# A change to a kernel

A Trainium2 kernel in raw Bass. Each change is traced through the code before it is run; then its result is given, and at the end why.

## The inputs

From the reference program:

~~~python
kernel_name = 'mk_adaln_d1_jaxref_r4_f33fa8'
_drawn_inputs = setup_inputs
def setup_inputs(seed: int=0):
    np.random.seed(seed)
    _w = jnp.asarray
    def _L0_attn_setup():
        import jax, jax.numpy as jnp
        import numpy as np
        B, T, C, H = (4, 1024, 512, 16)
        Dh = C // H
        def _feature_map(x):
            return jax.nn.elu(x) + 1.0
        key = jax.random.key(seed)
        ks = jax.random.split(key, 7)
        s = 0.02
        return {'x': jax.random.normal(ks[0], (B, T, C), dtype=jnp.float32), 'cos': jax.random.uniform(ks[1], (T, Dh), dtype=jnp.float32), 'sin': jax.random.uniform(ks[2], (T, Dh), dtype=jnp.float32), 'Wq': jax.random.normal(ks[3], (C, C), dtype=jnp.float32) * s, 'Wk': jax.random.normal(ks[4], (C, C), dtype=jnp.float32) * s, 'Wv': jax.random.normal(ks[5], (C, C), dtype=jnp.float32) * s, 'Wo': jax.random.normal(ks[6], (C, C), dtype=jnp.float32) * s}
    _L0_attn_in = _L0_attn_setup()
    def _L0_ffn_setup():
        import jax, jax.numpy as jnp
        import numpy as np
        IN_F, OUT_F = (512, 512)
        N_EXPERTS, RANK, TOP_K = (8, 128, 2)
        key = jax.random.key(seed)
        k_x, k_r, k_a, k_b = jax.random.split(key, 4)
        hidden_states = jax.random.normal(k_x, (4, 1024, IN_F), dtype=jnp.float32)
        router_w = jax.random.normal(k_r, (IN_F, N_EXPERTS), dtype=jnp.float32) * IN_F ** (-0.5)
        Wa = jax.random.normal(k_a, (N_EXPERTS, IN_F, RANK), dtype=jnp.float32) * IN_F ** (-0.5)
        Wb = jax.random.normal(k_b, (N_EXPERTS, RANK, OUT_F), dtype=jnp.float32) * RANK ** (-0.5)
        return {'hidden_states': hidden_states, 'router_w': router_w, 'Wa': Wa, 'Wb': Wb}
    _L0_ffn_in = _L0_ffn_setup()
    _L0_c = _w((lambda *s: np.random.randn(*s).astype(np.float32) * 0.05)(2, 512))
    _L0_wmod = _w((lambda *s: np.random.randn(*s).astype(np.float32) * 0.05)(512, 6 * 512) * 512 ** (-0.5))
    _d = {'L0_attn_x': _L0_attn_in['x'], 'L0_attn_cos': _L0_attn_in['cos'], 'L0_attn_sin': _L0_attn_in['sin'], 'L0_attn_Wq': _L0_attn_in['Wq'], 'L0_attn_Wk': _L0_attn_in['Wk'], 'L0_attn_Wv': _L0_attn_in['Wv'], 'L0_attn_Wo': _L0_attn_in['Wo'], 'L0_ffn_router_w': _L0_ffn_in['router_w'], 'L0_ffn_Wa': _L0_ffn_in['Wa'], 'L0_ffn_Wb': _L0_ffn_in['Wb'], 'L0_c': _L0_c, 'L0_wmod': _L0_wmod}
    _x0 = _d['L0_attn_x']
    _d['L0_attn_x'] = jax.random.normal(jax.random.fold_in(jax.random.key(seed), 1), (2, 1024, 512), dtype=_x0.dtype)
    del _x0
    return _d
def setup_inputs(seed=0):
    import zlib
    import numpy as np
    out = dict(_drawn_inputs(seed))
    spreads = {}
    factors = {'L0_attn_Wq': 8.0, 'L0_attn_Wk': 8.0, 'L0_attn_Wv': 6.904, 'L0_attn_Wo': 7.57}
    for name, (base, spread) in spreads.items():
        noise = np.random.default_rng([zlib.crc32(name.encode()), seed]).standard_normal(out[name].shape)
        drawn = base * np.exp(spread * noise) if base else spread * noise
        out[name] = jnp.asarray(drawn.astype(out[name].dtype))
    for name, factor in factors.items():
        out[name] = (out[name] * factor).astype(out[name].dtype)
    return out
~~~

## The kernel

This version passes the check below. Parts that the changes do not touch are left out, as marked.

~~~python
from contextlib import ExitStack
import concourse.bass as bass
from concourse import mybir
ALU = mybir.AluOpType
ACT = mybir.ActivationFunctionType
AX = mybir.AxisListType
F32 = mybir.dt.float32
F32R = mybir.dt.float32r
U32 = mybir.dt.uint32
P = 128
LN_EPS = 1e-5
DEN_EPS = 1e-6
# ... lines 13 to 15 left out
CA, SA, SB, CB, GA, GB = range(6)
IN_WMOD = [1, 0, 3, 4, 2, 5]
Q, K, V = range(3)
def adaln_block(nc, x, c_cols, wq, wk, wv, wo, router, wa, wb, wmod, out):
    TOK, C = x.shape
    B = c_cols.shape[2]
    E, R, _ = wb.shape
    KC = C // P
    NT = TOK // P
    TB = NT // B
    DH = 32
    H = C // DH
    NB = E * R // C
# ... lines 29 to 35 left out
    ROW = C * 4
    WQKV_AT = BASE
    WO_AT = WQKV_AT + 2 * 3 * KC * ROW
    XQ_AT = WO_AT + KC * ROW
    U_AT = XQ_AT + NT * ROW
    WA_AT = U_AT + 2 * B * KC * ROW
    MODS_AT = WA_AT + 2 * KC * NB * ROW
    STAGE_AT = MODS_AT + 6 * B * ROW
    SMALL_AT = STAGE_AT + 13 * ROW
    def at(name, shape, dt, offset):
        return nc.alloc_sbuf_tensor_at(name, shape, dt, offset=offset)
    w_hi = at("w_hi", [P, 3, KC, C], F32R, WQKV_AT)
    w_lo = at("w_lo", [P, 3, KC, C], F32R, WQKV_AT + 3 * KC * ROW)
    ROWLEN = C + 2
    G = 2
    TG = NT // G
    CAP = TG * P
    BLOCKS = 2 * TG + E - 1
# ... lines 54 to 60 stand in the diff
        block_end[0] += -(-n * width * 4 // 32) * 32
        return t
    x_blk = block_row("x_blk", XBLK, ROWLEN)
    wa_blk = block_row("wa_blk", WBLK, KC * R)
# ... lines 65 to 74 stand in the diff
    m_hi = at("m_hi", [P, B, KC, C], F32R, U_AT)
    m_lo = at("m_lo", [P, B, KC, C], F32R, U_AT + B * KC * ROW)
    wa_f = at("wa_f", [P, KC, E * R], F32, WA_AT + KC * NB * ROW)
    ROWS = 3
    rows = at("rows", [P, ROWS, 2, ROWLEN], F32, WA_AT)
    h2T = at("h2T", [P, C], F32, WA_AT + 2 * ROWS * ROWLEN * 4 + 16)
    wmod_raw = at("wmod_raw", [P, 6, KC, C], F32, U_AT)
    raw = at("w_raw", [P, 3, KC, C], F32, WQKV_AT + 3 * KC * ROW)
    mods = at("mods", [P, 6, B, C], F32, MODS_AT)
    def stage(name, n, dt=F32, rows=1, shape=None):
        return at(name, shape or [P, rows * C], dt, STAGE_AT + n * ROW)
# ... lines 86 to 107 left out
    def small(name, shape, dt=F32):
        n = 1
        for d in shape[1:]:
            n *= d
        t = at(name, shape, dt, small_end[0])
        small_end[0] += -(-n * 4 // 32) * 32
        return t
# ... lines 115 to 147 left out
    counting = small("counting", [P, 32], U32)
# ... lines 149 to 151 left out
    base_u = small("base_u", [P, G * E], U32)
    base_row = small("base_row", [P, G, E])
    cum_init = small("cum_init", [P, G, E])
    token_no = small("token_no", [P, 2, NT], U32)
    own = small("own", [P, 2, E])
# ... lines 157 to 163 stand in the diff
    ex_end = small("ex_end", [P, E])
    blk_expert_f = small("blk_expert_f", [P, BLOCKS])
# ... lines 166 to 169 left out
    blk_expert = small("blk_expert", [P, NBLK], U32)
    blk_row = small("blk_row", [P, NBLK], U32)
    blk_mask = small("blk_mask", [P, NBLK], U32)
    blk_to = small("blk_to", [P, NBLK], U32)
    slots = nc.dram_tensor("slots", [G * E * CAP, ROWLEN], F32, kind="Internal").ap()
    wa_by = nc.dram_tensor("wa_by", [E * P, KC * R], F32, kind="Internal").ap()
    parts = nc.dram_tensor("parts", [2 * TOK, C], F32, kind="Internal").ap()
    parts_t = parts.rearrange("(n p) c -> p n c", p=P)
    with ExitStack() as ctx:
# ... lines 179 to 187 left out
        def sem(name):
            return ctx.enter_context(nc.semaphore(name))
        c_in, wo_in, router_in, wa_in, wb_in = (sem(s) for s in ("c_in", "wo_in", "router_in", "wa_in", "wb_in"))
# ... lines 191 to 200 left out
        gate_step, gates_ready, wo_gated = sem("gate_step"), sem("gates_ready"), sem("wo_gated")
# ... lines 202 to 213 left out
        attn_mm, x1_ready = sem("attn_mm"), sem("x1_ready")
# ... lines 215 to 217 left out
            sem(s) for s in ("logit_mm", "logits_ready", "top2_step", "gap_ready", "ratio_ready"))
        own_ready, pos_mm, picked_ready, slot_ready, cum_ready = (
# ... lines 220 to 226 stand in the diff
        blk_in = [sem(f"blk_in{n}") for n in range(XBLK)]
        blk_out = [sem(f"blk_out{n}") for n in range(YBLK)]
        wa_copied = sem("wa_copied")
# ... lines 230 to 236 stand in the diff
        sp_passed, pool_passed, dve_passed, act_passed, pe_passed = (
            sem(s) for s in ("sp_passed", "pool_passed", "dve_passed", "act_passed", "pe_passed"))
# ... lines 239 to 251 left out
        TABLE = 15
# ... lines 253 to 259 stand in the diff
            for r, s in enumerate(sems):
# ... lines 261 to 266 stand in the diff
        block = ctx.enter_context(nc.Block())
        @block.sync
        def _(sp):
            def load_wmod(n):
                j = IN_WMOD[n]
                return sp.dma_start(wmod_raw[:, n, :, :], chunked(wmod[:, cols(j, C)]))
            def load_wo(b):
                return sp.dma_start(wo_f[:], chunked(wo)).then_inc(wo_in, 16)
            sp.dma_start(c_sb[:], c_cols).then_inc(c_in, 16)
            for n, arrived in ((CA, ca_in), (SA, sa_in)):
                for g in range(2):
                    k = slice(g * KC // 2, (g + 1) * KC // 2)
                    sp.dma_start(wmod_raw[:, n, k, :], chunked(wmod[:, cols(IN_WMOD[n], C)])[:, k, :]).then_inc(arrived[g], 16)
            sp.dma_start(xq[:, 0, :], x_t[:, 0, :]).then_inc(x_in[0], 16)
            for j, w in ((K, wk), (V, wv), (Q, wq)):
                sp.dma_start(raw[:, j, :, :], chunked(w)).then_inc(w_in[j], 16)
                if j == V:
                    sp.dma_start(xq[:, 1, :], x_t[:, 1, :]).then_inc(x_in[1], 16)
            load_wmod(SB).then_inc(sb_in, 16)
            sp.dma_start(xq[:, 2:TB, :], x_t[:, 2:TB, :]).then_inc(x_in[2], 16)
            for n in (CB, GA, GB):
                load_wmod(n).then_inc(wmod_in, 16)
            load_wo(0)
# ... lines 290 to 303 stand in the diff
                sp.wait_ge(qz_ready, n + 1)
                wait(sp, x1_ready, n - 1)
                sp.dma_start(xq[:, n, :], x_t[:, n, :]).then_inc(x_again[n % 2], 16)
            def store(n):
                sp.wait_ge(out_ready, n + 1)
                sp.dma_start(out_t[:, n, :], xq[:, n, :]).then_inc(out_done, 16)
            def load_block(s):
                if s % BLOCKS == 0:
                    g = s // BLOCKS
                    sp.wait_ge(tables_ready, g + 1)
                    in_all(sp, scattered, TG * (g + 1), 32)
                if s >= XBLK:
                    sp.wait_ge(xT_mm, s - XBLK + 1)
                    sp.wait_ge(to_ready, s - XBLK + 1)
                    sp.wait_ge(y_ready, s - XBLK + 1)
                first = sp.value_load(blk_row[0:1, s:s + 1], min_val=0, max_val=G * E * CAP - P)
                sp.dma_start(x_blk[:, s % XBLK, :], slots[bass.ds(first, P), :]).then_inc(blk_in[s % XBLK], 16)
            def load_wa(s):
                if s == 0:
                    sp.wait_ge(wa_sorted, 16 * KC)
                if s >= WBLK:
                    sp.wait_ge(up_mm, s - WBLK + 1)
                e = sp.value_load(blk_expert[0:1, s:s + 1], min_val=0, max_val=E - 1)
                sp.dma_start(wa_blk[:, s % WBLK, :], wa_by[bass.ds(e * P, P), :]).then_inc(wa_blk_in[s % WBLK], 16)
            def load_ahead(s):
# ... lines 329 to 334 left out
                if (s + 3) // BLOCKS == g:
# ... lines 336 to 348 stand in the diff
            sp.dma_start(wb_f[:].rearrange("p (e c) -> p e c", c=C), wb.rearrange("e r c -> r e c")).then_inc(wb_in, 16)
            for i in range(TB - 1, NT + 1):
                a, b, c = SLOT_BATCHES.get(i, NO_SLOTS)
                if a is not None:
                    load_ahead(a)
                if i + 1 < NT:
                    reload_x(i + 1)
# ... lines 356 to 373 stand in the diff
        @block.gpsimd
        def _(pool):
            nc.gpsimd.memset(ident[:], 1.0).then_inc(const_step, 1)
            pool.wait_ge(const_step, 1)
            nc.gpsimd.affine_select(out=ident[:], in_=ident[:], compare_op=ALU.is_equal, fill=0.0, base=0,
# ... lines 379 to 381 left out
            def routing_constants():
                nc.gpsimd.affine_select(out=before_it[:], in_=ones[:], compare_op=ALU.is_gt, fill=0.0, base=0,
                                        pattern=[[1, P]], channel_multiplier=-1).then_inc(route_consts, 1)
                nc.gpsimd.iota(counting[:], pattern=[[1, 32]], base=0, channel_multiplier=0).then_inc(route_step, 1)
                nc.gpsimd.iota(base_u[:], pattern=[[CAP, G * E]], base=0, channel_multiplier=0).then_inc(route_step, 1)
# ... lines 387 to 395 left out
                nc.gpsimd.tensor_scalar(steps_128[:], count_f[:, 0:E], float(P), None, ALU.mult).then_inc(route_consts, 1)
# ... lines 397 to 400 left out
            def inverse_std(m):
                pool.wait_ge(stats_ready, m + 1)
                wait_apart(pool, pool_passed, h_ready, m)
                nc.gpsimd.tensor_scalar(var_eps[:], mean_var[:, 1:2], LN_EPS, None, ALU.add).then_inc(var_ready, 1)
                pool.wait_ge(var_ready, m + 1)
                nc.gpsimd.tensor_tensor(rstd[:], var_eps[:], minus_half[:], ALU.pow).then_inc(rstd_ready, 1)
            def inverse_std_2(n):
                pool.wait_ge(stats2_ready, n + 1)
                wait(pool, h2_ready, n)
                nc.gpsimd.tensor_scalar(var_eps_2[:], mean_var_2[:, 1:2], LN_EPS, None, ALU.add).then_inc(var2_ready, 1)
# ... lines 411 to 413 left out
            def add_k(i, first):
# ... lines 415 to 417 left out
                    nc.gpsimd.tensor_copy(k_acc[:], k_sb[:]).then_inc(k_added, 1)
# ... lines 419 to 429 stand in the diff
                                        ALU.subtract).then_inc(mod_lo_ready, 1)
            for b in range(B):
                i = b * TB
                inverse_std(i + 1)
                if b == 0:
# ... lines 435 to 438 left out
                    with pool.Fori(2, GA + 1) as t:
# ... lines 440 to 443 left out
                    inverse_std(GA + 2)
                    for t in (GA, GA + 1):
# ... lines 446 to 448 left out
                    routing_constants()
# ... lines 450 to 457 stand in the diff
                wait_apart(pool, pool_passed, logits_ready, n)
                nc.gpsimd.tensor_scalar(sq_floor[:], sq_sum[:], NORM_FLOOR * NORM_FLOOR, None, ALU.max).then_inc(sq_floored, 1)
# ... lines 460 to 474 stand in the diff
                pool.wait_ge(to_ready, s + 1)
                nc.gpsimd.indirect_dma_start(
                    out=parts[:, :], out_offset=bass.IndirectOffsetOnAxis(ap=blk_to[:, s:s + 1], axis=0),
# ... lines 478 to 486 stand in the diff
            def step(i):
                a, b, c = SLOT_BATCHES.get(i, NO_SLOTS)
                t = i + TB + 1
# ... lines 490 to 498 stand in the diff
                    if s is not None:
# ... lines 500 to 506 stand in the diff
            for i in range(NT + 1):
                step(i)
# ... lines 509 to 517 stand in the diff
            act.wait_ge(c_in, 16)
# ... lines 519 to 522 left out
            def spread_mod(u, bank, n, b):
                wait_apart(act, act_passed, mod_mm, u + 1)
                nc.scalar.activation(mods[:, n, b, :], bank[:], ACT.Identity,
                                     bias=mod_bias[:, bass.ds(n, 1)]).then_inc(mod_ready, 1)
# ... lines 527 to 562 left out
            def tile(i, row=None, k_done=False, d=None):
# ... lines 564 to 568 left out
                if d is not None:
# ... lines 570 to 572 left out
                if d is not None:
                    split_mod(d, 0)
                if d is not None:
                    split_mod(d + 1, 1)
                phi_parts_q(i)
            def sum_k_out(b):
# ... lines 579 to 584 stand in the diff
                    nc.scalar.activation(m_hi[:, b, j, :], m_ps[b][j][:], ACT.Copy).then_inc(m_hi_ready, 1)
# ... lines 586 to 588 left out
            act.wait_ge(wmod_in, 16 * 3)
# ... lines 590 to 595 stand in the diff
            phi_parts_k(TB)
            split_m(0)
            def split_qz(n):
                act.wait_ge(qz_transposed, n + 1)
                wait(act, attn_mm, n)
                nc.scalar.activation(qzT_hi[:], t_ps[:], ACT.Copy).then_inc(qzT_hi_ready, 1)
# ... lines 602 to 605 left out
            def square_sum(n):
                act.wait_ge(h2_ready, n + 1)
                wait(act, norm_ready, n)
                if n >= ROWS:
                    act.wait_ge(scattered[n % ROWS], 32 * (n // ROWS))
                nc.scalar.activation(rows[:, n % ROWS, 1, 0:C], rows[:, n % ROWS, 0, 0:C], ACT.Square, accum_out=sq_sum[:]).then_inc(sq_ready, 1)
            def copy_row(n):
                act.wait_ge(sq_ready, n + 1)
                nc.scalar.activation(rows[:, n % ROWS, 1, 0:C], rows[:, n % ROWS, 0, 0:C], ACT.Copy).then_inc(row_copied, 1)
# ... lines 615 to 625 left out
            def weigh_y(s):
# ... lines 627 to 629 left out
                if s >= YBLK:
# ... lines 631 to 636 stand in the diff
                if (s + 1) % BLOCKS:
# ... lines 638 to 641 left out
            def step(i):
# ... lines 643 to 646 left out
                if t < NT:
# ... lines 648 to 657 stand in the diff
                    split_m(1)
                if b is not None:
# ... lines 660 to 670 left out
                if c is not None:
# ... lines 672 to 674 left out
            split_qz(0)
            phi_parts_q(TB)
            for i in range(NT + 1):
                step(i)
# ... lines 679 to 687 stand in the diff
            dve.wait_ge(const_ready, 1)
# ... lines 689 to 701 left out
            nc.vector.tensor_scalar(exp_c[:], exp_c[:], 1.0, None, ALU.add).then_inc(silu_step, 1)
# ... lines 703 to 705 left out
            nc.vector.tensor_tensor(silu_c[:], exp_c[:], c_sb[:], ALU.mult).then_inc(silu_ready, 1)
            dve.wait_ge(silu_ready, 1)
            nc.vector.tensor_tensor(silu_wide[:], ones[:].unsqueeze(1).broadcast_to((P, KC, P)),
                                    silu_c[:, :, 1].unsqueeze(2).broadcast_to((P, KC, P)), ALU.mult).then_inc(silu_wide_ready, 1)
# ... lines 710 to 782 left out
            def phi_k(i):
# ... lines 784 to 786 left out
                nc.vector.scalar_tensor_tensor(out=k_sb[:], in0=exp_k[:], scalar=1.0, in1=relu_k[:],
                                               op0=ALU.min, op1=ALU.add).then_inc(k_ready, 1)
            def phi_q(i):
                dve.wait_ge(q_parts, i + 1)
                nc.vector.scalar_tensor_tensor(out=xq[:, i, :], in0=exp_q[:], scalar=1.0, in1=relu_q[:],
                                               op0=ALU.min, op1=ALU.add).then_inc(q_ready, 1)
            def tile(i, b, d=None, row=None, gates=None):
                next_norm(i + 1, b)
                if gates is not None:
                    dve.wait_ge(mod_ready, B * (gates + GA + 1))
                    floor_gate(B * gates, gates + GA, 0)
                phi_k(i)
                if row is not None:
                    mod_sums(d, row, range(B))
                if gates is not None:
# ... lines 802 to 807 stand in the diff
                nc.vector.tensor_tensor(kv_sb[:].rearrange("p (j e) -> p j e", e=P),
                                        kv_ps[:].rearrange("p (j e) -> p j e", e=P),
                                        head_mask[:].unsqueeze(1).broadcast_to((P, KC, P)),
                                        ALU.mult).then_inc(kv_ready, 1)
# ... lines 812 to 824 left out
                tile(t, 0, B * t, t + 1)
# ... lines 826 to 831 stand in the diff
            rest_of_m(0)
            phi_k(TB)
            def normalise_q(n):
                ksum = mods[:, CA, n // TB, :]
                wait(dve, q_ksum_ready, n)
                nc.vector.tensor_tensor(q_ksum[:], xq[:, n, :], ksum, ALU.mult).then_inc(q_ksum_ready, 1)
                dve.wait_ge(q_ksum_ready, n + 1)
                nc.vector.tensor_reduce(den[:], q_ksum[:].rearrange("p (h d) -> p h d", d=DH), AX.X,
                                        ALU.add).then_inc(den_step, 1)
                dve.wait_ge(den_step, 3 * n + 1)
                nc.vector.tensor_scalar(den_eps[:], den[:], DEN_EPS, None, ALU.add).then_inc(den_step, 1)
# ... lines 843 to 846 left out
                nc.vector.tensor_tensor(qz[:].rearrange("p (h d) -> p h d", d=DH),
                                        xq[:, n, :].rearrange("p (h d) -> p h d", d=DH),
                                        z[:].unsqueeze(2).broadcast_to((P, H, DH)), ALU.mult).then_inc(qz_ready, 1)
# ... lines 850 to 852 left out
            def add_attention(n):
                dve.wait_ge(attn_mm, n + 1)
                dve.wait_ge(x_again[n % 2], rounds(n, 2))
                nc.vector.tensor_tensor(xq[:, n, :], xq[:, n, :], attn_ps[:], ALU.add).then_inc(x1_ready, 1)
                dve.wait_ge(x1_ready, n + 1)
            def modulate_2(n):
                b = n // TB
                if n >= ROWS:
                    dve.wait_ge(scattered[n % ROWS], 32 * (n // ROWS))
                nc.vector.scalar_tensor_tensor(out=rows[:, n % ROWS, 0, 0:C], in0=xq[:, n, :], scalar=mean_var_2[:, 0:1],
                                               in1=mods[:, CB, b, :], op0=ALU.subtract, op1=ALU.mult).then_inc(h2_scaled, 1)
# ... lines 864 to 867 left out
            def choose(n):
# ... lines 869 to 871 left out
                nc.vector.tensor_scalar(logits[:], logit_ps, inv_norm[:, 0:1], None, ALU.mult).then_inc(logits_ready, 1)
# ... lines 873 to 880 left out
                nc.vector.tensor_tensor(own[:], expert_no[:].unsqueeze(1).broadcast_to((P, 2, E)),
                                        top_at_f[:].unsqueeze(2).broadcast_to((P, 2, E)), ALU.is_equal).then_inc(own_ready, 1)
                dve.wait_ge(own_ready, 2 * n + 1)
                nc.vector.tensor_tensor(own_sum[:], own[:, 0, :], own[:, 1, :], ALU.add).then_inc(own_ready, 1)
            def end_rows(n):
                dve.wait_ge(ratio_ready, n + 1)
                nc.vector.tensor_scalar(ratio_1[:], ratio[:], 1.0, None, ALU.add).then_inc(weight_step, 1)
                nc.vector.tensor_copy(rows[:, n % ROWS, :, C:C + 1].bitcast(U32), token_no[:, :, n:n + 1])
                dve.wait_ge(weight_step, 2 * n + 1)
                nc.vector.reciprocal(rows[:, n % ROWS, 0, C + 1:C + 2], ratio_1[:]).then_inc(weight_step, 1)
                dve.wait_ge(weight_step, 2 * n + 2)
                nc.vector.tensor_tensor(rows[:, n % ROWS, 1, C + 1:C + 2], ratio[:], rows[:, n % ROWS, 0, C + 1:C + 2],
                                        ALU.mult).then_inc(row_ends_ready, 1)
            def find_slots(n):
                g = n // TG
                dve.wait_ge(pos_mm, n + 1)
                nc.vector.tensor_tensor(picked[:], own[:], pos_ps.unsqueeze(1).broadcast_to((P, 2, E)),
                                        ALU.mult).then_inc(picked_ready, 1)
                nc.vector.tensor_tensor(cum[:], cum[:], own_sum[:], ALU.add).then_inc(cum_ready, 1)
# ... lines 900 to 906 stand in the diff
                blocks = (P, BLOCKS, E)
                dve.wait_ge(total_mm, g + 1)
                nc.vector.tensor_tensor(ex_count[:], total_ps, base_row[:, g, :], ALU.subtract).then_inc(table_step, 1)
                if g + 1 < G:
                    nc.vector.tensor_copy(cum[:], cum_init[:, g + 1, :]).then_inc(cum_ready, 1)
                dve.wait_ge(table_step, first + 1)
                nc.vector.tensor_tensor(ex_more[:], ex_count[:].unsqueeze(2).broadcast_to((P, E, E)),
                                        steps_128[:].unsqueeze(1).broadcast_to((P, E, E)), ALU.is_gt).then_inc(table_step, 1)
                dve.wait_ge(table_step, first + 2)
                nc.vector.tensor_reduce(ex_blocks[:], ex_more[:], AX.X, ALU.add).then_inc(table_step, 1)
                dve.wait_ge(table_step, first + 3)
                nc.vector.tensor_tensor_scan(ex_end[:], ones[:, 0:E], ex_blocks[:], 0.0, ALU.mult, ALU.add).then_inc(table_step, 1)
                dve.wait_ge(table_step, first + 4)
                nc.vector.tensor_tensor(ex_le[:], ex_end[:].unsqueeze(1).broadcast_to(blocks),
                                        count_f[:, 0:BLOCKS].unsqueeze(2).broadcast_to(blocks), ALU.is_le).then_inc(table_step, 1)
                dve.wait_ge(table_step, first + 5)
                nc.vector.tensor_reduce(blk_expert_f[:], ex_le[:], AX.X, ALU.add).then_inc(table_step, 1)
                nc.vector.tensor_tensor(ex_start[:], ex_end[:].unsqueeze(1).broadcast_to(blocks), ex_le[:],
                                        ALU.mult).then_inc(table_step, 1)
                dve.wait_ge(table_step, first + 7)
                nc.vector.tensor_reduce(blk_first[:], ex_start[:], AX.X, ALU.max).then_inc(table_step, 1)
                nc.vector.tensor_tensor(ex_own[:], blk_expert_f[:].unsqueeze(2).broadcast_to(blocks),
                                        expert_no[:].unsqueeze(1).broadcast_to(blocks), ALU.is_equal).then_inc(table_step, 1)
                dve.wait_ge(table_step, first + 9)
                nc.vector.tensor_tensor(blk_off[:], count_f[:, 0:BLOCKS], blk_first[:], ALU.subtract).then_inc(table_step, 1)
                nc.vector.tensor_tensor(ex_own[:], ex_own[:], ex_count[:].unsqueeze(1).broadcast_to(blocks),
                                        ALU.mult).then_inc(table_step, 1)
                nc.vector.tensor_scalar(blk_expert_f[:], blk_expert_f[:], float(E - 1), None, ALU.min).then_inc(table_step, 1)
                dve.wait_ge(table_step, first + 12)
                nc.vector.tensor_scalar(blk_off[:], blk_off[:], float(P), float(CAP - P), ALU.mult, ALU.min).then_inc(table_step, 1)
                nc.vector.tensor_reduce(blk_left[:], ex_own[:], AX.X, ALU.add).then_inc(table_step, 1)
                nc.vector.tensor_copy(blk_expert[:, here], blk_expert_f[:])
                dve.wait_ge(table_step, first + 14)
                nc.vector.scalar_tensor_tensor(out=blk_row_f[:], in0=blk_expert_f[:], scalar=float(CAP), in1=blk_off[:],
                                               op0=ALU.mult, op1=ALU.add).then_inc(table_step, 1)
                nc.vector.tensor_tensor(blk_left[:], blk_left[:], blk_off[:], ALU.subtract).then_inc(tables_left, 1)
                dve.wait_ge(table_step, first + TABLE)
                dve.wait_ge(tables_left, g + 1)
                nc.vector.tensor_scalar(blk_mask[:, here], blk_left[:], row_no[:, 0:1], None, ALU.is_gt)
                nc.vector.tensor_scalar(blk_row[:, here], blk_row_f[:], float(g * E * CAP), None, ALU.add).then_inc(tables_ready, 1)
            def find_rows_to(s):
                dve.wait_ge(blk_in[s % XBLK], rounds(s, XBLK))
                dve.wait_ge(tables_ready, s // BLOCKS + 1)
                nc.vector.copy_predicated(blk_to[:, s:s + 1], blk_mask[:, s:s + 1],
                                          x_blk[:, s % XBLK, C:C + 1].bitcast(U32)).then_inc(to_ready, 1)
            def copy_wa(s):
                if s >= WBLK:
                    dve.wait_ge(up_mm, s - WBLK + 1)
                dve.wait_ge(tables_ready, s // BLOCKS + 1)
                e = dve.value_load(blk_expert[0:1, s:s + 1], min_val=0, max_val=E - 1)
                nc.vector.tensor_copy(wa_blk[:, s % WBLK, :].rearrange("p (k r) -> p k r", r=R),
                                      wa_f[:, :, bass.ds(e * R, R)]).then_inc(wa_copied, 1)
            def gate_y(s):
                dve.wait_ge(y_mm, s + 1)
                dve.wait_ge(blk_out[s % YBLK], 16 * (s // YBLK))
                nc.vector.scalar_tensor_tensor(out=y_blk[:, s % YBLK, :], in0=y_ps[:],
                                               scalar=x_blk[:, s % XBLK, C + 1:C + 2], in1=mods[:, GB, 1, :],
# ... lines 964 to 980 stand in the diff
                if i >= 1:
# ... lines 982 to 984 left out
                if t + 1 < NT:
                    statistics(t + 1, xq[:, t + 1, :])
# ... lines 987 to 992 stand in the diff
                    find_rows_to(a)
                if t < NT:
                    phi_k(t)
                if t + 1 < NT:
                    modulate(t + 1, xq[:, t + 1, :], mods[:, CA, 1, :], mods[:, SA, 1, :])
# ... lines 998 to 1000 left out
                if b is not None:
                    find_rows_to(b)
                if i + 1 < NT:
# ... lines 1004 to 1020 stand in the diff
            rest_of_hT(TB + 1)
# ... lines 1022 to 1027 left out
            for j in range(BLOCKS):
                find_rows_to(BLOCKS + j)
                if j + 2 < BLOCKS:
# ... lines 1031 to 1040 stand in the diff
        def _(pe):
            mm = nc.tensor.matmul
# ... lines 1043 to 1159 left out
            def transpose_qz(n):
                pe.wait_ge(qz_ready, n + 1)
                wait(pe, qzT_lo_ready, n)
                wait(pe, h2T_ready, n - 1)
                if n == 0:
                    pe.wait_ge(m_ready, KC)
                for k in range(KC):
                    last = nc.tensor.transpose(t_ps[:, cols(k)], qz[:, cols(k)], ident[:])
                last.then_inc(qz_transposed, 1)
# ... lines 1169 to 1190 left out
            def positions(n):
                pe.wait_ge(own_ready, 2 * n + 2)
                if n + n // TG:
                    pe.wait_ge(cum_ready, n + n // TG)
                mm(pos_ps, before_it[:], own_sum[:], start=True, stop=False)
                mm(pos_ps, ones[:], cum[:], start=False, stop=True).then_inc(pos_mm, 1)
            def totals(g):
                pe.wait_ge(cum_ready, TG * (g + 1) + g)
                pe.wait_ge(picked_ready, TG * (g + 1))
                mm(total_ps, ones[:], cum[:], start=True, stop=True).then_inc(total_mm, 1)
# ... lines 1201 to 1219 left out
            def block_down(s, e):
# ... lines 1221 to 1224 left out
                mm(y_ps[:], upT_blk[:, s % 2, :], wb_f[:, bass.ds(e * C, C)], start=True, stop=True).then_inc(y_mm, 1)
# ... lines 1226 to 1236 left out
            def step(i):
                a, b, c = SLOT_BATCHES.get(i, NO_SLOTS)
                t = i + TB + 1
                if t < NT:
# ... lines 1241 to 1254 stand in the diff
                        transpose_h(t + 1)
                    times_q(t)
                if i == TB - 1:
                    make_m(1)
                if b is not None:
                    block_slot(b)
                if i < NT:
# ... lines 1262 to 1269 stand in the diff
                    route(i)
# ... lines 1271 to 1313 left out
~~~

## The check

Each version is built for the chip and then run in the instruction-level simulator with its race detector on. The run must end, and the outputs must be finite and agree with the reference within bounds. A version can fail by a data race, a semaphore race, a deadlock, NaN or inf, wrong values, a read of memory that it has not written, or a refusal by the build. The simulator fills memory that was never written with NaN and refuses most reads of bytes that still belong to an earlier tile. The race detector takes semaphore waits and drains, with what follows from them, as order. Queue order serves between TensorE's matmuls and transposes, except in the row-tile case below; on another engine it does not order a compute instruction's write after an earlier compute instruction's read, whatever the distance. It also counts as data races, when nothing orders them, two engines on one PSUM bank and 32-partition quadrant, reads included; two matmuls from different row tiles of one tiling mode into one bank and quadrant; and two Pool instructions in which different Q7 cores both read or both write the same 16 partitions, the cores being counted from each operand's start partition. A wait on an engine's compute instruction covers its earlier compute instructions. Most reads of SBUF or PSUM bytes last written under another tensor's name are refused, padding included.

## Change 1, to the kernel above

~~~diff
--- before.py
+++ after.py
@@ -54,7 +54,7 @@
     NBLK = G * BLOCKS
     wb_f = at("wb_f", [P, E * C], F32, WQKV_AT)
     BLOCK_AT = WQKV_AT + E * ROW
-    XBLK, WBLK, YBLK, PARTS = 5, 3, 3, 3
+    XBLK, WBLK, YBLK = 5, 3, 3
     block_end = [BLOCK_AT]
     def block_row(name, n, width, dt=F32):
         t = at(name, [P, n, width], dt, block_end[0])
@@ -65,10 +65,8 @@
     xT_blk = block_row("xT_blk", 2, C)
     upT_blk = block_row("upT_blk", 2, P)
     y_blk = block_row("y_blk", YBLK, C)
-    part_0 = block_row("part_0", PARTS, C)
-    part_1 = block_row("part_1", PARTS, C)
-    last_0 = at("last_0", [P, TG, C], F32, U_AT)
-    last_1 = at("last_1", [P, TG, C], F32, U_AT + TG * ROW)
+    part_0 = at("part_0", [P, TG, C], F32, U_AT)
+    part_1 = at("part_1", [P, TG, C], F32, U_AT + TG * ROW)
     assert block_end[0] <= XQ_AT
     wo_f = at("wo_f", [P, KC, C], F32, WO_AT)
     xq = at("xq", [P, NT, C], F32, XQ_AT)
@@ -157,7 +155,7 @@
     own_sum = small("own_sum", [P, E])
     cum = small("cum", [P, E])
     picked = small("picked", [P, 2, E])
-    slot = small("slot", [P, 2, 2], U32)
+    slot = small("slot", [P, ROWS, 2], U32)
     slot_f = small("slot_f", [P, 2])
     ex_count = small("ex_count", [P, E])
     ex_blocks = small("ex_blocks", [P, E])
@@ -220,7 +218,7 @@
             sem(s) for s in ("own_ready", "pos_mm", "picked_ready", "slot_ready", "cum_ready"))
         slot_summed = sem("slot_summed")
         weight_step, row_ends_ready, row_copied = sem("weight_step"), sem("row_ends_ready"), sem("row_copied")
-        filled = sem("filled")
+        filled = [sem(f"filled{g}") for g in range(G)]
         scattered = [sem(f"scattered{n}") for n in range(ROWS)]
         route_step, route_consts = sem("route_step"), sem("route_consts")
         total_mm, table_step, tables_left, tables_ready = (sem(s) for s in ("total_mm", "table_step", "tables_left", "tables_ready"))
@@ -230,7 +228,7 @@
         wa_sorted, wa_blk_in = sem("wa_sorted"), [sem(f"wa_blk_in{n}") for n in range(WBLK)]
         xT_mm, xT_ready, up_mm, up_ready = (sem(s) for s in ("xT_mm", "xT_ready", "up_mm", "up_ready"))
         y_mm, y_ready, to_ready = (sem(s) for s in ("y_mm", "y_ready", "to_ready"))
-        part_in = [sem(f"part_in{n}") for n in range(PARTS)]
+        part_in = [sem(f"part_in{n}") for n in range(TG)]
         last_in = [[sem(f"last_in{n}_{half}") for half in range(2)] for n in range(TG // 2)]
         half_added = sem("half_added")
         parts_added, parts_gated, out_ready = sem("parts_added"), sem("parts_gated"), sem("out_ready")
@@ -253,7 +251,7 @@
         SLOT_BATCHES = {9: (None, 0, 1), 10: (2, 3, 4), 11: (5, 6, 7), 12: (8, 9, 10), 13: (11, 12, 13), 14: (14, 15, 16),
                         15: (17, 18, 19), 16: (20, 21, 22)}
         NO_SLOTS = (None, None, None)
-        PARTS_FROM = 6
+        PARTS_FROM = 4
         def rounds(s, n):
             return 16 * (s // n + 1)
         def in_all(eng, sems, upto, each=16):
@@ -261,6 +259,9 @@
                 n = len(range(r, upto, len(sems)))
                 if n:
                     eng.wait_ge(s, each * n)
+        def part_of(j, lag):
+            t = (j - PARTS_FROM - lag) // 2
+            return t if (j - PARTS_FROM - lag) % 2 == 0 and 0 <= t < TG else None
         def load_last(eng, n, half, dst):
             t = half * NT + TG + 2 * n
             eng.dma_start(dst[:, 2 * n:2 * n + 2, :], parts_t[:, t:t + 2, :]).then_inc(last_in[n][half], 16)
@@ -290,14 +291,10 @@
             sp.dma_start(router_raw[:], router).then_inc(router_in, 16)
             sp.dma_start(wa_f[:], chunked(wa)).then_inc(wa_in, 16)
             sp.dma_start(xq[:, TB:NT, :], x_t[:, TB:NT, :]).then_inc(x_in[3], 16)
-            FILL = 4
             sp.wait_ge(wa_in, 16)
             for k in range(KC):
                 sp.dma_start(wa_by.rearrange("(e p) (k r) -> p e k r", p=P, r=R)[:, :, k, :],
                              wa_f[:, k, :].rearrange("p (e r) -> p e r", r=R)).then_inc(wa_sorted, 16)
-            sp.dma_start(slots.rearrange("(p m r) c -> p m (r c)", p=P, r=FILL),
-                         wa_f[:].rearrange("p k n -> p (k n)")[:, 0:FILL * ROWLEN].unsqueeze(1).broadcast_to(
-                             (P, G * E * CAP // P // FILL, FILL * ROWLEN))).then_inc(filled, 16)
             sp.wait_ge(m_mm, KC)
             load_wo(1)
             def reload_x(n):
@@ -336,13 +333,6 @@
                     load_block(s + 3)
                 if g == 0 and (s + 2) // BLOCKS == g:
                     load_wa(s + 2)
-            def load_parts(n):
-                if n == 0:
-                    in_all(sp, blk_out, BLOCKS)
-                if n >= PARTS:
-                    sp.wait_ge(out_ready, n - PARTS + 1)
-                for half, dst in ((0, part_0), (1, part_1)):
-                    sp.dma_start(dst[:, n % PARTS, :], parts_t[:, half * NT + n, :]).then_inc(part_in[n % PARTS], 16)
             for n in range(TB):
                 reload_x(n)
             sp.wait_ge(q_mm, NT)
@@ -356,18 +346,18 @@
                 for s in (b, c):
                     if s is not None:
                         load_ahead(s)
+            stored = 0
             for j in range(BLOCKS):
                 load_ahead(BLOCKS + j)
-                t = (j - PARTS_FROM) // 2
-                if j >= PARTS_FROM and j % 2 == 0 and t < TG:
-                    load_parts(t)
-                    if t >= 2:
-                        store(t - 2)
-            for t in range(TG - 2, TG):
-                store(t)
+                if part_of(j, 7) is not None:
+                    store(stored)
+                    stored += 1
+            for n in range(stored, TG):
+                store(n)
+            sp.wait_ge(out_ready, TG)
             in_all(sp, blk_out, NBLK)
             for n in range(TG // 2):
-                load_last(sp, n, 0, last_0)
+                load_last(sp, n, 0, part_0)
             for n in range(TG, NT):
                 store(n)
             sp.wait_ge(out_done, 16 * NT)
@@ -419,11 +409,6 @@
                 else:
                     pool.wait_ge(k_added, i)
                     nc.gpsimd.tensor_tensor(k_acc[:], k_acc[:], k_sb[:], ALU.add).then_inc(k_added, 1)
-            def gate_wo(b):
-                pool.wait_ge(wo_in, 16 * (b + 1))
-                pool.wait_ge(gates_ready, 2)
-                nc.gpsimd.tensor_tensor(wo_f[:], wo_f[:], mods[:, GA, b, :].unsqueeze(1).broadcast_to((P, KC, C)),
-                                        ALU.mult).then_inc(wo_gated, 1)
             def rest_of_mod(d, b):
                 pool.wait_ge(mod_hi_ready, d + 1 - B)
                 nc.gpsimd.tensor_tensor(mod_acc_lo[b][:], mod_acc[b][:], f32(mod_acc_hi[b][:]),
@@ -450,8 +435,6 @@
                 else:
                     for t in (TB - 2, TB - 1):
                         inverse_std(t + 1)
-                        if t == TB - 2:
-                            gate_wo(b)
                         add_k(t, False)
             def inverse_norm(n):
                 pool.wait_ge(sq_ready, n + 1)
@@ -460,15 +443,15 @@
                 pool.wait_ge(sq_floored, n + 1)
                 nc.gpsimd.tensor_tensor(inv_norm[:], sq_floor[:], minus_half[:], ALU.pow).then_inc(norm_ready, 1)
             def scatter_rows(n):
-                if n == 0:
-                    pool.wait_ge(filled, 16)
+                if n % TG == 0:
+                    pool.wait_ge(filled[n // TG], 16)
                 pool.wait_ge(slot_ready, n + 1)
                 pool.wait_ge(row_ends_ready, n + 1)
                 for k in range(2):
                     if k == 1:
                         pool.wait_ge(row_copied, n + 1)
                     nc.gpsimd.indirect_dma_start(
-                        out=slots[:, :], out_offset=bass.IndirectOffsetOnAxis(ap=slot[:, n % 2, k:k + 1], axis=0),
+                        out=slots[:, :], out_offset=bass.IndirectOffsetOnAxis(ap=slot[:, n % ROWS, k:k + 1], axis=0),
                         in_=rows[:, n % ROWS, k, :], in_offset=None).then_inc(scattered[n % ROWS], 16)
             def scatter_block(s):
                 pool.wait_ge(y_ready, s + 1)
@@ -478,9 +461,8 @@
                     in_=y_blk[:, s % YBLK, :], in_offset=None, bounds_check=2 * TOK - 1,
                     oob_is_err=False).then_inc(blk_out[s % YBLK], 16)
             def add_parts(n):
-                pool.wait_ge(part_in[n % PARTS], 32 * (n // PARTS + 1))
-                nc.gpsimd.tensor_tensor(part_0[:, n % PARTS, :], part_0[:, n % PARTS, :], part_1[:, n % PARTS, :],
-                                        ALU.add).then_inc(parts_added, 1)
+                pool.wait_ge(part_in[n], 32)
+                nc.gpsimd.tensor_tensor(part_0[:, n, :], part_0[:, n, :], part_1[:, n, :], ALU.add).then_inc(parts_added, 1)
             def block_slot(s):
                 if s % BLOCKS:
                     scatter_block(s - 1)
@@ -490,9 +472,9 @@
                 if t < NT:
                     if t + 1 < NT:
                         inverse_std(t + 1)
-                    if t == NT - 2:
-                        gate_wo(1)
                     add_k(t, False)
+                if i and i % TG == 0:
+                    scatter_rows(i - 1)
                 if i < NT:
                     inverse_std_2(i)
                 for s in (a, b):
@@ -500,7 +482,7 @@
                         block_slot(s)
                 if i < NT:
                     inverse_norm(i)
-                if i >= 1:
+                if i >= 1 and i % TG:
                     scatter_rows(i - 1)
                 if c is not None:
                     block_slot(c)
@@ -509,9 +491,8 @@
             scatter_block(BLOCKS - 1)
             for j in range(BLOCKS):
                 block_slot(BLOCKS + j)
-                t = (j - PARTS_FROM) // 2 - 1
-                if j >= PARTS_FROM and j % 2 == 0 and 0 <= t < TG:
-                    add_parts(t)
+                if part_of(j, 3) is not None:
+                    add_parts(part_of(j, 3))
             scatter_block(NBLK - 1)
         @block.scalar
         def _(act):
@@ -579,6 +560,11 @@
                 act.wait_ge(ksum_mm, b + 1)
                 act.wait_ge(h_ready, (b + 1) * TB)
                 nc.scalar.activation(mods[:, CA, b, :], ksum_ps[b][:], ACT.Copy).then_inc(ksum_ready, 1)
+            def fill_slots(g):
+                fill = 4
+                act.dma_start(slots[g * E * CAP:(g + 1) * E * CAP, :].rearrange("(p m r) c -> p m (r c)", p=P, r=fill),
+                              wa_f[:].rearrange("p k n -> p (k n)")[:, 0:fill * ROWLEN].unsqueeze(1).broadcast_to(
+                                  (P, E * CAP // P // fill, fill * ROWLEN))).then_inc(filled[g], 16)
             def split_m(b):
                 for j in range(KC):
                     act.wait_ge(m_mm, b * KC + j + 1)
@@ -590,6 +576,9 @@
             with act.Fori(2, 5) as t:
                 tile(t, t, d=B * t)
             tile(GA + 1, GA + 1)
+            act.wait_ge(wa_in, 16)
+            for g in range(G):
+                fill_slots(g)
             for i in (TB - 2, TB - 1):
                 tile(i)
             sum_k_out(0)
@@ -631,6 +620,12 @@
                     act.wait_ge(blk_out[s % YBLK], 16 * (s // YBLK))
                 nc.scalar.activation(y_blk[:, s % YBLK, :], y_ps[:], ACT.Copy,
                                      scale=x_blk[:, s % XBLK, C + 1:C + 2]).then_inc(y_ready, 1)
+            def load_parts(n):
+                if n == 0:
+                    in_all(act, blk_out, BLOCKS)
+                    act.wait_ge(x1_ready, NT)
+                for half, dst in ((0, part_0), (1, part_1)):
+                    act.dma_start(dst[:, n, :], parts_t[:, half * NT + n, :]).then_inc(part_in[n], 16)
             def block_slot(s):
                 if s % BLOCKS == 0:
                     copy_xT(s)
@@ -648,10 +643,10 @@
                     phi_parts_k(t)
                 if t == NT - 1:
                     sum_k_out(1)
+                if i + 1 < NT:
+                    split_qz(i + 1)
                 if a is not None:
                     block_slot(a)
-                if i + 1 < NT:
-                    split_qz(i + 1)
                 if t < NT:
                     copy_v(t)
                 if i == TB - 1:
@@ -679,9 +674,12 @@
             weigh_y(BLOCKS - 1)
             for j in range(BLOCKS):
                 block_slot(BLOCKS + j)
+                if part_of(j, 0) is not None:
+                    load_parts(part_of(j, 0))
             in_all(act, blk_out, NBLK)
+            act.wait_ge(out_ready, TG)
             for n in range(TG // 2):
-                load_last(act, n, 1, last_1)
+                load_last(act, n, 1, part_1)
         @block.vector
         def _(dve):
             nc.vector.memset(head_mask[:], 0.0).then_inc(const_ready, 1)
@@ -802,6 +800,11 @@
                     floor_gate(B * gates + 1, gates + GA, 1)
                 rest_of_hT(i + 1)
                 phi_q(i)
+            def gate_wo(b):
+                dve.wait_ge(wo_in, 16 * (b + 1))
+                dve.wait_ge(gates_ready, 2)
+                nc.vector.tensor_tensor(wo_f[:], wo_f[:], mods[:, GA, b, :].unsqueeze(1).broadcast_to((P, KC, C)),
+                                        ALU.mult).then_inc(wo_gated, 1)
             def mask_kv(b):
                 dve.wait_ge(kv_mm, (b + 1) * TB)
                 wait(dve, m_mm, b * KC)
@@ -826,6 +829,7 @@
             for g in range(2):
                 tile(TB - 3 + g, 0, gates=g)
             dve.wait_ge(x_in[3], 16)
+            gate_wo(0)
             tile(TB - 1, 1)
             mask_kv(0)
             next_norm(TB + 1, 1)
@@ -900,7 +904,7 @@
                 dve.wait_ge(picked_ready, n + 1)
                 nc.vector.tensor_reduce(slot_f[:], picked[:], AX.X, ALU.add).then_inc(slot_summed, 1)
                 dve.wait_ge(slot_summed, n + 1)
-                nc.vector.tensor_copy(slot[:, n % 2, :], slot_f[:]).then_inc(slot_ready, 1)
+                nc.vector.tensor_copy(slot[:, n % ROWS, :], slot_f[:]).then_inc(slot_ready, 1)
             def make_tables(g):
                 here = slice(g * BLOCKS, (g + 1) * BLOCKS)
                 first = TABLE * g
@@ -964,17 +968,17 @@
                                                op0=ALU.mult, op1=ALU.mult).then_inc(y_ready, 1)
             def finish(n):
                 dve.wait_ge(parts_added, n + 1)
-                nc.vector.tensor_tensor(part_0[:, n % PARTS, :], part_0[:, n % PARTS, :], mods[:, GB, n // TB, :],
+                nc.vector.tensor_tensor(part_0[:, n, :], part_0[:, n, :], mods[:, GB, n // TB, :],
                                         ALU.mult).then_inc(parts_gated, 1)
                 dve.wait_ge(parts_gated, n + 1)
-                nc.vector.tensor_tensor(xq[:, n, :], xq[:, n, :], part_0[:, n % PARTS, :], ALU.add).then_inc(out_ready, 1)
+                nc.vector.tensor_tensor(xq[:, n, :], xq[:, n, :], part_0[:, n, :], ALU.add).then_inc(out_ready, 1)
             def finish_last(n):
                 t = n - TG
                 dve.wait_ge(last_in[t // 2][0], 16)
-                nc.vector.tensor_tensor(xq[:, n, :], xq[:, n, :], last_0[:, t, :], ALU.add).then_inc(half_added, 1)
+                nc.vector.tensor_tensor(xq[:, n, :], xq[:, n, :], part_0[:, t, :], ALU.add).then_inc(half_added, 1)
                 dve.wait_ge(last_in[t // 2][1], 16)
                 dve.wait_ge(half_added, t + 1)
-                nc.vector.tensor_tensor(xq[:, n, :], xq[:, n, :], last_1[:, t, :], ALU.add).then_inc(out_ready, 1)
+                nc.vector.tensor_tensor(xq[:, n, :], xq[:, n, :], part_1[:, t, :], ALU.add).then_inc(out_ready, 1)
             def step(i):
                 a, b, c = SLOT_BATCHES.get(i, NO_SLOTS)
                 t = i + TB + 1
@@ -987,6 +991,10 @@
                 if i + 1 == TB:
                     mask_kv(1)
                     dve.wait_ge(ksum_ready, B)
+                if i and i % TG == 0:
+                    end_rows(i - 1)
+                    find_slots(i - 1)
+                    make_tables(i // TG - 1)
                 if i + 1 < NT:
                     normalise_q(i + 1)
                 if a is not None:
@@ -1004,17 +1012,17 @@
                     rest_of_qz(i + 1)
                 if i < NT:
                     modulate_2(i)
-                if i >= 1:
+                if i >= 1 and i % TG:
                     end_rows(i - 1)
                     find_slots(i - 1)
+                if t == NT - 2:
+                    gate_wo(1)
                 if i == TB - 1:
                     rest_of_m(1)
                 if t + 1 < NT:
                     rest_of_hT(t + 1)
                 if c is not None:
                     find_rows_to(c)
-                if i and i % TG == 0:
-                    make_tables(i // TG - 1)
             dve.wait_ge(ksum_ready, 1)
             dve.wait_ge(wo_gated, 1)
             normalise_q(0)
@@ -1031,10 +1039,10 @@
                     copy_wa(BLOCKS + j + 2)
                 if j:
                     gate_y(BLOCKS + j - 1)
-                t = (j - PARTS_FROM) // 2 - 1
-                if j >= PARTS_FROM and j % 2 == 0 and 0 <= t < TG:
-                    finish(t)
+                if part_of(j, 5) is not None:
+                    finish(part_of(j, 5))
             gate_y(NBLK - 1)
+            finish(TG - 1)
             for n in range(TG, NT):
                 finish_last(n)
         @block.tensor
@@ -1241,14 +1249,21 @@
                     times_k(t)
                 if t == NT - 1:
                     sum_k(1)
-                if i >= 1:
+                early = t < NT or i % TG == 0
+                if i >= 1 and early:
                     positions(i - 1)
                 if i < NT:
                     attention(i)
+                if i >= 1 and not early:
+                    positions(i - 1)
+                if i and i < NT and i % TG == 0:
+                    totals(i // TG - 1)
+                if i + 1 < NT:
+                    transpose_qz(i + 1)
                 if a is not None:
                     block_slot(a)
-                if i + 1 < NT:
-                    transpose_qz(i + 1)
+                if i == NT:
+                    totals(i // TG - 1)
                 if t < NT:
                     times_v(t)
                     if t + 1 < NT:
@@ -1262,8 +1277,6 @@
                     transpose_h2(i)
                 if t < NT:
                     add_kv(t, t - TB)
-                if i and i % TG == 0:
-                    totals(i // TG - 1)
                 if c is not None:
                     block_slot(c)
                 if i < NT:
~~~

### Trace

**Step 1. The hunks in order.** With TOK=2048, C=512 and B=2: NT=16, TB=8, TG=8, G=2, KC=4, E=8, CAP=1024, BLOCKS=23, NBLK=46.
- PARTS is removed. `part_0`/`part_1` become [P, 8, C] at U_AT and U_AT+8·ROW, replacing `last_0`/`last_1`.
- `slot` becomes [P, ROWS, 2], indexed by n % 3.
- `filled` becomes two semaphores and `part_in` eight. PARTS_FROM is 4, and `part_of(j, lag)` is new.
- SP loses the fill, `load_parts` and its blk_out wait. Its stores are rescheduled, and it gains a wait on out_ready 8.
- Pool loses `gate_wo`. `scatter_rows` waits filled[g] and runs earlier at i=8 and 16. `add_parts` is reindexed.
- ACT gains `fill_slots` and `load_parts`. `split_qz` moves ahead of `block_slot(a)`, and a wait on out_ready is added.
- DVE gains `gate_wo`. At i=8 and 16, `end_rows`, `find_slots` and `make_tables` run before `normalise_q`. `finish` moves.
- PE moves `positions`, `totals` and `transpose_qz`.

**Step 2. Space and names.** `part_0` takes 8 rows of 2048 B and `part_1` another 8. Together they fill the 16 rows from U_AT to WA_AT exactly. The block area shrinks. `slot` needs 24 B, padded to 32; before it was 16 B, padded to 32. ROWS is set before `slot`. Six semaphores are added. Left-out lines hide the total, so it cannot be formed.

**Step 3. Do part loads overwrite live `m_hi`/`m_lo`?** The first load is at ACT j=4, after `act.wait_ge(x1_ready, NT)`. `add_attention(15)` waits attn_mm 16 before that increment, so every attention matmul has read m. Later `load_parts` calls follow on the same issuing queue, after the wait. The new tenant is written by DMA under its own name, and `add_parts` waits `part_in[n]` at 32, the sum of its only two DMAs.

**Step 4. Can blk_out be met by wrong increments?** `in_all(act, blk_out, BLOCKS)` waits 128, 128, 112. Scatter 24 also increments blk_out[0]. It needs y_ready 25, and `gate_y(24)` first waits blk_out[0] at 16·8=128. Scatter s+3 cannot start before scatter s has landed, so the thresholds have one meaning. Scatter 22 is issued by Pool before its loop and needs ACT's `weigh_y(22)`, which precedes ACT's loop. No cycle forms.

**Step 5. The part pipeline.**
- `load_parts(t)` is at j=4+2t, giving t=0..7 at j=4..18.
- `add_parts(t)` is at j=7+2t, with t=7 at j=21.
- `finish(t)` is at j=9+2t, giving t=0..6 up to j=21. `finish(7)` follows the loop.
- Stores are at j=11,13,...,21, which is six of them, n=0..5. The tail loop adds 6 and 7.

Each is done once and in order. Pool at j=7 runs `scatter_block(29)`, fed by `gate_y(29)` in DVE's j=7, before DVE's first `finish` at j=9. The stages only look backwards.

**Step 6. Reuse for the last halves.** SP overwrites `part_0` after out_ready 8. `finish(7)` increments it after both the gating and the final read. `part_1` is last read by `add_parts(7)`, which parts_added orders before `finish(7)`; ACT also waits out_ready 8. `finish_last` then waits last_in for each half.

**Step 7. Fill.** The destination slice has 8192 rows, and "(p m r)" with p=128, r=4 gives m=16. The source broadcast count is 8·1024/128/4=16, with rows of 4·514=2056 elements on both sides. ACT waits `wa_in` 16, raised by an SP load with no SP wait printed ahead of it. `wa_f` is afterwards only read in the printed lines. The `rows` and `h2T` allocations end at WA_AT+14400, below `wa_f` at +16384. Groups are disjoint in `slots`: Pool waits filled[0] at n=0 and filled[1] at n=8. SP's block loads wait on the scatters, which follow those waits. Each DMA engine gets about 8·16 runs, far below the 65,535 limit in the Trainium skill's DMA page.

**Step 8. Slot ring.** At i=8, `find_slots(7)` precedes `modulate_2(8)`. It writes slot[1], last used by scatter 4. `modulate_2(7)` already waited scattered[1] at 64, covering scatters 1 and 4. For other i, `modulate_2(n)` precedes `find_slots(n)` and waits scatter n−3. A ring of two would have been short here; three is enough.

**Step 9. `gate_wo` on DVE.** `gate_wo(0)` waits wo_in 16 and gates_ready 2, after both gate tiles. `load_wo(1)` is issued after m_mm 4. `gate_wo(1)` runs at i=5 and waits 32, and SP issues that load before its reload loop, so nothing in step 5 holds it back. Was the old Pool increment giving DVE an order over earlier Pool work through `dve.wait_ge(wo_gated, 1)`? Each `inverse_std` ends in rstd_ready. DVE's normalisation of later tiles consumes rstd from Pool instructions after the old gate, though the exact wait line is left out. Pool's dropped gates_ready wait is replaced by its later `stats_ready` waits, which cover earlier DVE writes. Both inputs start at partition 0, so the operands are legal.

**Step 10. Does step 8 deadlock?** DVE: choose(7), `end_rows(7)`, `find_slots(7)` waiting pos_mm 8, `make_tables(0)` waiting total_mm 1, then `normalise_q(9)`. PE: t=17 and i%8=0, so `early` holds and `positions(7)` comes first (own_ready 16, cum_ready 7). Then `attention(8)` runs, whose qz split comes from step 7. Then `totals(0)` waits cum_ready 8 and picked_ready 8, both from `find_slots(7)`. `transpose_qz(9)` comes after. This order is acyclic.

`end_rows(7)` needs ratio_ready 8. If ACT made the ratio after `split_qz(9)`, a cycle would close. The ACT ratio line is left out. The four hidden lines opening ACT's step have room for it, but this is not proved. The same holds for `copy_row(7)`, needed by Pool's earlier scatter; it waits only sq_ready 8, available in step 7.

**Step 11. Step 16.** PE does `positions(15)`, `block_slot(20)`, then `totals(1)`, waiting cum_ready 17: sixteen tiles plus the reset in `make_tables(0)`. DVE sits in `make_tables(1)` meanwhile. Block 20 belongs to group 0, whose y is weighed on ACT, and its table was ready with `make_tables(0)`. `find_rows_to(20)` is later on DVE. Pool's scatter of block 20 waits for it, but of to_ready SP's load of block 20 needs only 16. `find_rows_to(19)` was in step 15. No printed line makes `block_slot(20)` on PE need DVE's later work.

**Step 12. PSUM.** If `pos_ps` and `total_ps` share a bank, `totals` waits picked_ready, which is DVE's read of `pos_ps`. The next route(8) needs h2 of tile 8, made on DVE after `make_tables(0)` has read `total_ps`. For i=7 and i from 9 to 15, `positions` follows `attention`; it still waits own_ready, after the logits were read. `transpose_qz` keeps qzT_lo_ready and h2T_ready for `t_ps`, and its order against `transpose_h2` is unchanged. ACT's `split_qz` moves in parallel with it, so their pairing holds.

**Step 13. Weighing.** No printed line leads to a fault. The riskiest new access is the DMA into `part_0`/`part_1` over the m matrices, closed by `act.wait_ge(x1_ready, NT)`. The earlier slot write is closed by the ring of three. The remaining risk is a cycle in step 8 through hidden ACT lines, or a hidden alias of the table scratch. The forecast is that the version passes.

Verdict before the run: it passes the check (chance of passing: 77 in 100).

### Result

The version passed the check. It also gave the right result on a Trainium2 chip.

## Why change 1 passed

A near version failed with a data race:

~~~text
RaceCondition: Single-core race (core 0)
WRITE(slot_141) without proper synchronization with prior op READ(slot_141) that updates scattered2 to 48, but this WRITE only waited on scattered2 >= 32.
Prior Instruction I-1714 :  PL DMACopy out=[dt.float32@slots_set:[[514, 16384], [1, 514]]] in=[dt.float32@rows_64_set+2056:[[3084, 128], [1, 514]], dt.uint32@slot_141_set+2:[[4, 128], [1, 1]], R[Pool_last_index_1712]] queue=qPoolDynamic mode=Copy oob_is_err=True cce_op=AluOpType.bypass single_packet=False ant_dge_precooked=False  update:S[scattered2]+=16
[cut]
~~~

From that version to this one:

~~~diff
--- before.py
+++ after.py
@@ -156,5 +156,5 @@
     cum = small("cum", [P, E])
     picked = small("picked", [P, 2, E])
-    slot = small("slot", [P, 2, 2], U32)
+    slot = small("slot", [P, ROWS, 2], U32)
     slot_f = small("slot_f", [P, 2])
     ex_count = small("ex_count", [P, E])
@@ -452,5 +452,5 @@
                         pool.wait_ge(row_copied, n + 1)
                     nc.gpsimd.indirect_dma_start(
-                        out=slots[:, :], out_offset=bass.IndirectOffsetOnAxis(ap=slot[:, n % 2, k:k + 1], axis=0),
+                        out=slots[:, :], out_offset=bass.IndirectOffsetOnAxis(ap=slot[:, n % ROWS, k:k + 1], axis=0),
                         in_=rows[:, n % ROWS, k, :], in_offset=None).then_inc(scattered[n % ROWS], 16)
             def scatter_block(s):
@@ -905,5 +905,5 @@
                 nc.vector.tensor_reduce(slot_f[:], picked[:], AX.X, ALU.add).then_inc(slot_summed, 1)
                 dve.wait_ge(slot_summed, n + 1)
-                nc.vector.tensor_copy(slot[:, n % 2, :], slot_f[:]).then_inc(slot_ready, 1)
+                nc.vector.tensor_copy(slot[:, n % ROWS, :], slot_f[:]).then_inc(slot_ready, 1)
             def make_tables(g):
                 here = slice(g * BLOCKS, (g + 1) * BLOCKS)
~~~

The easiest place to break was the slot-index buffer. At i=8 and i=16 the change runs `find_slots(i - 1)` before any `modulate_2(i)`.

The near version kept two entries, `slot[:, n % 2, :]`. There `find_slots(7)` writes entry 1, which the scatter of tile 5 reads as offsets. Tile 5 counts on `scattered[2]`. Tile 2 brings it to 32, and tile 5's k=0 DMA brings it to 48, its k=1 DMA to 64. By then DVE had waited only in `modulate_2(5)`, for `32 * (n // ROWS)` = 32. The message names this reader: `slot_141_set+2`, `rows_64_set+2056`, "updates scattered2 to 48". The writer's id is cut, so `find_slots(7)` is the likely one. In the kernel before the change, `modulate_2(8)` waited for 64 on `scattered[2]` ahead of that write.

With `slot = small("slot", [P, ROWS, 2], U32)`, tile 7 writes entry 1, last read by tile 4. `modulate_2(7)` has waited for 64 on `scattered[1]`, which covers both of tile 4's DMAs. At i=16, tile 15 writes entry 0, last read by tile 12, and `modulate_2(15)` has waited for 160.

The deciding rule, from the check and the message, is that the write to a reused entry needs a wait or a drain, or what follows from one, that covers its last reader; here that is a wait for the scatter's full count. The near version on a chip: not run.

The trace in hindsight. The forecast was right. Step 8 decided it: it found that `find_slots(7)` precedes `modulate_2(8)`, that three entries move the last reader back to tile 4, and that "A ring of two would have been short here". The near version's message confirms this.



Step 8 did not count tile 15 by itself; its general sentence, that `modulate_2(n)` waits for scatter n−3, covers it, here with the wait for 160. Steps 9, 10 and 12 rested partly on left-out lines: the wait for rstd, ACT's ratio line, and whether `pos_ps` and `total_ps` share a bank. The passing run settles the feared cycle through ACT at i=8 and shows no ordering fault from moving `gate_wo`. The bank layout itself remains unprinted. The correct chip run is separate evidence for this version.

To carry over. When a change moves a producer ahead of a wait that it relied on, recount for each ring entry it writes the last reader and the semaphore value already waited for. Do this at the moved iterations, here i=8 and i=16, and not only in the ordinary ones.
